# A change to a kernel

A Trainium2 kernel in raw Bass. Each change is traced through the code before it is run; then its result is given, and at the end why.

## The inputs

From the reference program:

~~~python
kernel_name = 'mk_seq_postln_d1_jaxref_r8_4a6538'
_drawn_inputs = setup_inputs
def setup_inputs(seed: int=0):
    np.random.seed(seed)
    _w = jnp.asarray
    def _L0_attn_setup():
        import jax, jax.numpy as jnp
        import numpy as np
        D_MODEL = 128
        NUM_HEADS = 16
        HEAD_DIM = D_MODEL // NUM_HEADS
        MAX_SEQ_LEN = 256
        def _rope_tables(seq_len, head_dim):
            inv_freq = 1.0 / 10000.0 ** (jnp.arange(0, head_dim, 2, dtype=jnp.float32) / head_dim)
            pos = jnp.arange(seq_len, dtype=jnp.float32)
            freqs = jnp.einsum('i,j->ij', pos, inv_freq)
            return (jnp.cos(freqs), jnp.sin(freqs))
        def _apply_rope(x, cos_half, sin_half):
            x_even = x[..., ::2]
            x_odd = x[..., 1::2]
            rot_even = x_even * cos_half - x_odd * sin_half
            rot_odd = x_even * sin_half + x_odd * cos_half
            return jnp.stack([rot_even, rot_odd], axis=-1).reshape(x.shape)
        key = jax.random.key(seed)
        ks = jax.random.split(key, 9)
        B, S = (2, 256)
        glorot = lambda k: jax.random.normal(k, (D_MODEL, D_MODEL), dtype=jnp.float32) * (1.0 / np.sqrt(D_MODEL))
        return {'x': jax.random.normal(ks[0], (B, S, D_MODEL), dtype=jnp.float32), 'wq': glorot(ks[1]), 'bq': jnp.zeros((D_MODEL,), jnp.float32), 'wk': glorot(ks[2]), 'bk': jnp.zeros((D_MODEL,), jnp.float32), 'wv': glorot(ks[3]), 'bv': jnp.zeros((D_MODEL,), jnp.float32), 'wo': glorot(ks[4]), 'bo': jnp.zeros((D_MODEL,), jnp.float32)}
    _L0_attn_in = _L0_attn_setup()
    def _L0_ffn_setup():
        import jax, jax.numpy as jnp
        import numpy as np
        H = 128
        E = 8
        B, S = (4, 256)
        key = jax.random.key(seed)
        k1, k2, k3, k4 = jax.random.split(key, 4)
        x = jax.random.normal(k1, (B, S, H), dtype=jnp.float32)
        wg = jax.random.normal(k2, (H, E), dtype=jnp.float32) * 0.02
        W = jax.random.normal(k3, (E, H, H), dtype=jnp.float32) * 0.02
        b = jax.random.normal(k4, (E, H), dtype=jnp.float32) * 0.02
        return {'x': x, 'wg': wg, 'W': W, 'b': b}
    _L0_ffn_in = _L0_ffn_setup()
    _d = {'L0_attn_x': _L0_attn_in['x'], 'L0_attn_wq': _L0_attn_in['wq'], 'L0_attn_bq': _L0_attn_in['bq'], 'L0_attn_wk': _L0_attn_in['wk'], 'L0_attn_bk': _L0_attn_in['bk'], 'L0_attn_wv': _L0_attn_in['wv'], 'L0_attn_bv': _L0_attn_in['bv'], 'L0_attn_wo': _L0_attn_in['wo'], 'L0_attn_bo': _L0_attn_in['bo'], 'L0_ffn_wg': _L0_ffn_in['wg'], 'L0_ffn_W': _L0_ffn_in['W'], 'L0_ffn_b': _L0_ffn_in['b']}
    _x0 = _d['L0_attn_x']
    _d['L0_attn_x'] = jax.random.normal(jax.random.fold_in(jax.random.key(seed), 1), (16, 256, 128), dtype=_x0.dtype)
    del _x0
    return _d
def setup_inputs(seed=0):
    import zlib
    import numpy as np
    out = dict(_drawn_inputs(seed))
    spreads = {'L0_attn_bq': (0.0, 0.456),
     'L0_attn_bk': (0.0, 0.573),
     'L0_attn_bv': (0.0, 0.1),
     'L0_attn_bo': (0.0, 0.1)}
    factors = {'L0_ffn_b': 8.0}
    for name, (base, spread) in spreads.items():
        noise = np.random.default_rng([zlib.crc32(name.encode()), seed]).standard_normal(out[name].shape)
        drawn = base * np.exp(spread * noise) if base else spread * noise
        out[name] = jnp.asarray(drawn.astype(out[name].dtype))
    for name, factor in factors.items():
        out[name] = (out[name] * factor).astype(out[name].dtype)
    return out
~~~

## The kernel

This version passes the check below. Parts that the changes do not touch are left out, as marked.

~~~python
import numpy as np
import concourse.bass as bass
from concourse import mybir
from contextlib import ExitStack
B, S, D = 16, 256, 128
H, HD = 16, 8
E = 8
TOK_TILES = S // 128
CAPACITY = B * S // E
GROUPS, GH = 4, 4
BLK = 32
NBLK = S // BLK
SCORE_ROWS = GH * 3 * HD
# ... lines 14 to 16 left out
SCALE = float(1.0 / np.sqrt(np.float32(HD)))
V_PITCH, V_ROW = 160, 640
V_WINDOW = [0, 96, 320, 416]
CHUNKS = [[(j, (2 * h, 2 * h + 1))] for j in range(4) for h in range(2)]
CHUNKS += [[(4, (0, 1, 2, 3))], [(5, (0, 1, 2, 3)), (7, (0, 1, 2, 3))], [(6, (0, 1, 2, 3))]]
NCH = len(CHUNKS)
# ... lines 23 to 33 left out
def width(j):
    return S - BLK * j
def parts_of(chunk):
    col, out = 0, []
# ... lines 38 to 42 left out
def columns_of(chunk):
    return sum(width(j) * len(gs) for j, gs in chunk)
def layer_kernel(nc, x, wq, bq, wk, bk, wv, bv, wo, bo, wg, W, b, const, expert_rows, out):
    f32, fr, bf = mybir.dt.float32, mybir.dt.float32r, mybir.dt.bfloat16
    ALU, ACT, AX = mybir.AluOpType, mybir.ActivationFunctionType, mybir.AxisListType
    x_t = x.rearrange("b (n p) d -> b p n d", p=128)
    out_t = out.rearrange("b (n p) d -> b p n d", p=128)
    shape = [B, 2, GROUPS, GH, 3, HD, S]
    plain = nc.dram_tensor("plain_parts", shape, f32, kind="Internal").ap()
    turned = nc.dram_tensor("turned_parts", shape, f32, kind="Internal").ap()
    with ExitStack() as ctx:
# ... lines 54 to 60 left out
        def C(name, rows=slice(0, 128)):
            at, w = CONSTS[name]
            return cst[rows, at:at + w]
        w_in = sb("w_in", [128, 5, 128])
        w_hi, w_lo = sb("w_hi", [128, 5, 128], fr), sb("w_lo", [128, 5, 128], fr)
        bias_rows = sb("bias_rows", [1, 6, 128])
        bias_cols = sb("bias_cols", [128, 5])
# ... lines 68 to 70 left out
        PR = 3
        probs = sb("probs", [128, PR, 512])
# ... lines 73 to 77 left out
        rot_c, rot_s = rot_cs[:, 0], rot_cs[:, 1]
# ... lines 79 to 81 left out
        ident_bf, mask_a_bf, mask_b_bf = sb("ident_bf", [128, 128], bf), sb("mask_a_bf", [128, BLK], bf), sb("mask_b_bf", [128, BLK], bf)
        stacked_r = sb("stacked_r", [128, BLK], fr)
        before_bf, ones_bf = sb("before_bf", [128, 128], bf), sb("ones_bf", [128, 128], bf)
        zero = sb("zero", [128, 1])
        one, minus_half = sb("one", [1, 128]), sb("minus_half", [128, 2])
        x_in = sb("x_in", [128, 2, 128])
        xt_hi = [sb(f"xt_hi{p}", [128, S], fr) for p in range(2)]
        xt_lo = [sb(f"xt_lo{p}", [128, S], fr) for p in range(2)]
        rot = sb("rot", [128, 2, S])
        rot_hi, rot_lo = sb("rot_hi", [128, 2, S], fr), sb("rot_lo", [128, 2, S], fr)
# ... lines 92 to 100 left out
        k_diag = [sb(f"k_diag{p}", [128, GROUPS, GH, S], fr) for p in range(2)]
        q_plain = [sb(f"q_plain{p}", [128, GROUPS, S], fr) for p in range(2)]
# ... lines 103 to 107 left out
        y_sel, y_out = sb("y_sel", [128, 2, 128]), sb("y_out", [128, 2, 128])
# ... lines 109 to 118 left out
        route = sb("route", [128, S], fr)
        ps_a = [pb(f"ps_a{i}", [128, 512]) for i in range(2)]
        ps_b = [pb(f"ps_b{i}", [128, 512]) for i in range(2)]
        ps_pv = pb("ps_pv", [128, 2, S])
        ps_m = pb("ps_m", [128, 2, 512])
        ps_n = pb("ps_n", [128, 512])
# ... lines 125 to 136 left out
        s_ = {n: sem(n) for n in names}
        def after(eng, name, t, per=1, k=0):
            n = t * per + k
            if isinstance(n, int):
                n = min(n, B * per)
                if n <= 0:
                    return
            eng.wait_ge(s_[name], n)
        def parts_free(eng, a):
            after(eng, "a_parts_written", a, PARTS_WRITTEN)
            after(eng, "b_parts_written", a, PARTS_WRITTEN)
        def of_seq(v, t):
            return v[t] if isinstance(t, int) else v[bass.ds(t, 1)].squeeze(0)
        def diag_block(t, g, j):
            return t[:, g, :, :].rearrange("p h x -> p (h x)")[:, j:GH * S:NBLK]
        def is_step(s, first):
            return isinstance(s, int) and s == first
        def has(t):
            return not isinstance(t, int) or 0 <= t < B
        def maxima_at(slot, a, b):
            if slot < NCH - EARLY:
                return (b, slot + EARLY) if has(b) else (None, 0)
            if slot >= SLOTS - EARLY:
                return (a, slot - (SLOTS - EARLY)) if has(a) else (None, 0)
# ... lines 161 to 172 stand in the diff
        Q_HI, Q_LO, K_HI, K_LO = (0, 1), (2,), (1, 2), (0,)
        @block.sync
        def _(sp):
            sp.dma_start(cst[:, :], const).then_inc(s_["tables_loaded"], 16)
            sp.dma_start(x_in[:, :, :], of_seq(x_t, 0)).then_inc(s_["x_loaded"], 16)
            w = s_["w_loaded"]
            for i, a in ((0, wq), (2, wk), (4, wv)):
                sp.dma_start(w_in[:, i, :], a).then_inc(w, 16)
            for i, a in ((0, bq), (2, bk), (4, bv), (5, bo)):
                sp.dma_start(bias_rows[:, i, :], a.rearrange("(o n) -> o n", o=1)).then_inc(w, 16)
            w = s_["late_loaded"]
            sp.dma_start(w_exp[:, :, :], W.rearrange("e f h -> f e h")).then_inc(w, 16)
            sp.dma_start(wo_in[:, :], wo).then_inc(w, 16)
            sp.dma_start(wg_in[:, :], wg).then_inc(w, 16)
# ... lines 187 to 212 stand in the diff
                        sp.nop(nofuse=True)
                        for tau in taus:
                            sp.dma_start(of_seq(dst, a)[qk, :, :, tau].rearrange("g h d x -> (g h) d x"),
# ... lines 216 to 224 left out
                    qp, kp = of_seq(turned, a)[0], of_seq(plain, a)[1]
                    if is_step(s, -1) or is_step(s, 0):
                        sp.wait_ge(s_["start_pool"], 1 + 2 * a)
                    after(sp, "a_ready", a - 2, NCH, NCH)
                    sp.dma_start(k_plain[q][0:SCORE_ROWS, :, :].bitcast(f32), kp.rearrange("g h t d x -> (h t d) g x"))\
                        .then_inc(s_[f"aops_loaded{q}"], 16)
                    for hl in range(GH):
                        sp.dma_start(q_diag[q][24 * hl:24 * hl + 24, :, hl, :].bitcast(f32),
# ... lines 233 to 238 stand in the diff
            def inverse_deviation(mv, rs, n, d):
                after(pool, f"mv{n}_done", d, 2, 2)
                pool.nop(nofuse=True)
                pool.tensor_scalar(rs[:, :], mv[:, :, 1], EPS, None, ALU.add).then_inc(s_[f"ve{n}_done"], 1)
                after(pool, f"ve{n}_done", d, 1, 1)
                pool.tensor_tensor(rs[:, :], rs[:, :], minus_half[:, :], ALU.pow).then_inc(s_[f"rs{n}_done"], 1)
            def output(e):
# ... lines 246 to 249 left out
                for t in range(2):
                    last = pool.tensor_scalar(y_out[:, t, :], z2[:, t, :], mv2[:, t, 0:1], rs2[:, t:t + 1],
                                              ALU.subtract, ALU.mult)
                last.then_inc(s_["out_done"], 1)
                after(pool, "out_done", e, 1, 1)
                pool.nop(nofuse=True)
                pool.dma_start(of_seq(out_t, e), y_out[:, :, :]).then_inc(s_["stored"], 16)
# ... lines 257 to 261 left out
            pool.memset(q_plain[0][:, :, :].bitcast(f32), 0.0).then_inc(s_["start_pool"], 1)
            def start_late():
                pool.memset(q_diag[1][:, :, :, :].bitcast(f32), 0.0)
                pool.memset(k_plain[1][:, :, :].bitcast(f32), 0.0).then_inc(s_["start_pool"], 1)
                pool.memset(seen[:, :], 0.0)
# ... lines 267 to 273 stand in the diff
                    if is_step(s, 2):
                        pool.wait_ge(s_["late_dve"], 4)
                    pool.tensor_tensor(x_bias[:, :, :], x_res[:, :, :],
                                       out_bias[:, :].unsqueeze(1).broadcast_to([128, 2, 128]), ALU.add)\
                        .then_inc(s_["xb_done"], 1)
                    inverse_deviation(mv1, rs1, 1, d)
                if has(a):
                    after(pool, "rothi_done", a, 1, 1)
                    parts_free(pool, a)
                    pool.tensor_tensor(rot_lo[:, :, :], rot[:, :, :], rot_hi[:, :, :].bitcast(f32), ALU.subtract)\
                        .then_inc(s_["rotlo_done"], 1)
                if is_step(s, -1):
                    start_late()
                if has(b):
                    after(pool, "vrows_done", b, 1, 1)
                    after(pool, "pv_ready", b - 2, NCH, NCH)
                    if has(a):
                        after(pool, "rotlo_done", a, 1, 1)
                    elif has(d):
                        after(pool, "rs1_done", d, 1, 1)
                    pool.nop(nofuse=True)
                    for jj in range(4):
                        for hl in range(GH):
                            dst = v_diag[p][BLK * hl:BLK * hl + BLK, jj:NBLK:4, :].rearrange("p t (g c) -> p t g c", c=V_PITCH)
                            src = v_rows[BLK * jj:BLK * jj + BLK, :, :].rearrange("p t (g c) -> p t g c", g=GROUPS)
                            last = pool.tensor_copy(dst[:, :, :, HD * hl:HD * hl + HD], src[:, :, :, HD * hl:HD * hl + HD])
                    last.then_inc(s_["v_done"], 1)
                    after(pool, "v_done", b, 1, 1)
                if has(d):
                    after(pool, "loc_ready", d, 1, 1)
                    for t in range(TOK_TILES):
                        pool.tensor_tensor(seen[:, :], seen[:, :], chosen[:, t, :], ALU.add).then_inc(s_["seen_done"], 1)
# ... lines 306 to 308 left out
            all_steps(pool, step)
            output(B - 1)
# ... lines 311 to 326 stand in the diff
                    last = act.activation(to[32 * g:32 * g + 32, :], ps_pv[rows:rows + 32, g // 2, :], ACT.Copy)
                return last
            act.wait_ge(s_["start_dve"], 1)
# ... lines 330 to 336 stand in the diff
                    if has(c) and 0 <= k < NCH:
                        n = columns_of(CHUNKS[k])
                        after(act, "b_ready", c, NCH, k + 1)
# ... lines 340 to 373 stand in the diff
                        for i in range(4):
                            last = act.activation(max_rows[:, :].rearrange("m (i2 i r) -> m i i2 r", i2=2, i=4)[:, i],
                                                  ps_n[32 * i:32 * i + 32, 0:2 * BLK].rearrange("m (i2 r) -> m i2 r", i2=2),
                                                  ACT.Copy)
                        last.then_inc(s_["maxrows_done"], 1)
# ... lines 379 to 392 left out
        def _(dve):
# ... lines 394 to 397 left out
            for i in (0, 2):
                for t, rows in ((w_in, 128), (bias_rows, 1)):
                    src, dst = (t[0:rows, i + o, :].rearrange("p (m two) -> p m two", two=2) for o in (0, 1))
                    dve.tensor_scalar(dst[:, :, 0], src[:, :, 1], -1.0, None, ALU.mult)
                    last = dve.tensor_copy(dst[:, :, 1], src[:, :, 0])
            last.then_inc(s_["swapped"], 1)
            dve.wait_ge(s_["swapped"], 1)
            dve.tensor_copy(w_hi[:, :, :], w_in[:, :, :]).then_inc(s_["w_split"], 1)
            dve.wait_ge(s_["w_split"], 1)
            dve.tensor_tensor(w_lo[:, :, :], w_in[:, :, :], w_hi[:, :, :].bitcast(f32), ALU.subtract)\
                .then_inc(s_["w_split"], 1)
            dve.wait_ge(s_["bias_ps"], 1)
            dve.tensor_copy(bias_cols[:, :], ps_n[:, 0:5]).then_inc(s_["bias_done"], 1)
# ... lines 411 to 423 stand in the diff
                dve.wait_ge(s_["late_dve"], 2)
                dve.tensor_tensor(we_lo[:, :, :], turned_w, we_hi[:, :, :].bitcast(f32), ALU.subtract)\
# ... lines 426 to 431 stand in the diff
                dve.tensor_copy(route_rows[0:E, :], rows_in[:, :])
                dve.tensor_copy(route_rows[32:33, :], b_row[:, :]).then_inc(s_["late_dve"], 1)
                dve.wait_ge(s_["late_dve"], 5)
                dve.tensor_tensor(route_rows[64:65, :], b_row[:, :], route_rows[32:33, :].bitcast(f32), ALU.subtract)
                dve.tensor_tensor(wg_parts[:, 1, :], wg_in[:, :], wg_parts[:, 0, :].bitcast(f32), ALU.subtract)\
                    .then_inc(s_["late_dve"], 1)
                dve.wait_ge(s_["start_dve"], 2)
                dve.wait_ge(s_["start_act"], 1)
                for p in range(2):
                    for g in range(GROUPS):
                        last = dve.tensor_copy(v_diag[p][:, :, V_PITCH * g + 32:V_PITCH * g + 64],
                                               C("head_cols")[:, 0:32].unsqueeze(1).broadcast_to([128, NBLK, 32]))
                last.then_inc(s_["late_dve"], 1)
# ... lines 445 to 451 left out
            def add_experts(e):
                after(dve, "out_done", e)
                for t in range(2):
                    after(dve, "moe_taken", e, 2, t + 1)
                    after(dve, "gk_done", e, 1, 1)
                    last = dve.scalar_tensor_tensor(out=z2[:, t, :], in0=y_sel[:, t, :], scalar=gate_kept[:, t:t + 1],
                                                    in1=x1[:, t, :], op0=ALU.mult, op1=ALU.add)
# ... lines 459 to 467 stand in the diff
                        if k == 0:
                            after(dve, "widened", t)
                        col = 0
                        for j, gs in CHUNKS[k]:
                            n = len(gs) * width(j)
                            last = dve.tensor_reduce(row_max[:, NBLK - 1 - j, gs[0]:gs[-1] + 1],
                                                     ps_a[k % 2][:, col:col + n].rearrange("p (g x) -> p g x", g=len(gs)),
# ... lines 475 to 484 stand in the diff
                    if slot == 2 and has(d):
                        after(dve, "pv_copied", d, 1, 1)
                        after(dve, "y_ready", d)
                        after(dve, "den_done", d, 1, 1)
# ... lines 489 to 510 stand in the diff
                        dve.tensor_tensor(z1[:, :, :], ps_n[:, 0:2 * 128].rearrange("p (t f) -> p t f", t=2),
                                          x_bias[:, :, :], ALU.add).then_inc(s_["z1_done"], 1)
                        after(dve, "z1_done", d, 1, 1)
                        norm_stats(z1, st1, mv1, 1, d)
                    if slot == 5 and has(d):
                        after(dve, "rs1_done", d, 1, 1)
                        for t in range(2):
                            dve.tensor_scalar(x1[:, t, :], z1[:, t, :], mv1[:, t, 0:1], rs1[:, t:t + 1],
                                              ALU.subtract, ALU.mult).then_inc(s_["x1_done"], 1)
                    if slot == 11 and has(e):
                        norm_stats(z2, st2, mv2, 2, e)
                    if slot == 7 and has(d):
# ... lines 523 to 528 stand in the diff
                            .then_inc(s_["logits_done"], 1)
                        after(dve, "logits_done", d, 1, 1)
                        dve.tensor_reduce(top[:, :], logits[:, :, :], AX.X, ALU.max).then_inc(s_["top_done"], 1)
                        after(dve, "top_done", d, 1, 1)
                        dve.tensor_tensor(below[:, :, :], logits[:, :, :], top[:, :].unsqueeze(2).broadcast_to([128, 2, E]),
                                          ALU.subtract).then_inc(s_["below_done"], 1)
                        after(dve, "below_done", d, 1, 1)
                        dve.scalar_tensor_tensor(out=rank[:, :, :], in0=below[:, :, :], scalar=0.0,
                                                 in1=C("tie").unsqueeze(1).broadcast_to([128, 2, E]),
                                                 op0=ALU.is_ge, op1=ALU.mult).then_inc(s_["rank_done"], 1)
                        after(dve, "rank_done", d, 1, 1)
                        dve.tensor_reduce(first[:, :], rank[:, :, :], AX.X, ALU.max).then_inc(s_["first_done"], 1)
                        after(dve, "first_done", d, 1, 1)
                        after(dve, "seen_done", d, 2)
                        dve.tensor_tensor(chosen[:, :, :], rank[:, :, :], first[:, :].unsqueeze(2).broadcast_to([128, 2, E]),
# ... lines 544 to 549 stand in the diff
                                          row_max[:, :, :].rearrange("p i g -> p (i g)").unsqueeze(2).broadcast_to([128, NBLK * GROUPS, GH]),
                                          C("head_is").unsqueeze(1).broadcast_to([128, NBLK * GROUPS, GH]), ALU.mult)\
# ... lines 552 to 555 left out
                        dve.tensor_tensor(max_parts[:, :, H:2 * H], max_wide[:, :, :], max_parts[:, :, 0:H].bitcast(f32),
                                          ALU.subtract).then_inc(s_["parted"], 1)
                    if slot == 10 and has(d):
                        after(dve, "egate_done", d, 1, 1)
                        dve.tensor_reduce(e_sum[:, :], e_gate[:, :, :], AX.X, ALU.add).then_inc(s_["gate_sum"], 1)
# ... lines 561 to 564 left out
                        dve.scalar_tensor_tensor(out=kept[:, :, :], in0=ps_loc, scalar=float(CAPACITY),
                                                 in1=chosen_f[:, :, :], op0=ALU.is_lt, op1=ALU.mult)\
                            .then_inc(s_["route_done"], 1)
                        after(dve, "route_done", d, 1, 1)
# ... lines 569 to 579 stand in the diff
        @block.tensor
        def _(pe):
            pe.wait_ge(s_["swapped"], 1)
            for i in range(5):
                mm = pe.matmul(ps_n[:, i:i + 1], bias_rows[0:1, i, :], one[0:1, 0:1], start=(i == 0), stop=True, skip_group_check=True)
            mm.then_inc(s_["bias_ps"], 1)
            pe.wait_ge(s_["bias_done"], 1)
            pe.wait_ge(s_["tables_loaded"], 16)
            def start_late():
                pe.wait_ge(s_["late_loaded"], LATE_LOADED)
                pe.wait_ge(s_["roped"], 1)
                for e in range(E):
                    mm = pe.transpose(ps_m[:, e // 4, 128 * (e % 4):128 * (e % 4) + 128], w_exp[:, e, :], C("ident"))
                mm.then_inc(s_["late_pe"], 1)
# ... lines 594 to 609 stand in the diff
                    o = ps_m[:, h, :].rearrange("p (e f) -> p e f", e=4)
                    tok = slice(128 * t, 128 * t + 128)
                    three(o, (x1t_hi[:, tok], x1t_lo[:, tok]), (we_hi[:, 4 * h:4 * h + 4, :], we_lo[:, 4 * h:4 * h + 4, :]),
                          True, False)
                    if h == 0:
                        after(pe, "route_done", d, 1, 1)
                    mm = pe.matmul(ps_m[:, h, :], route[:, tok], route_rows[:, 512 * h:512 * h + 512],
                                   start=False, stop=True, skip_group_check=True)
                mm.then_inc(s_["moe_ready"], 1)
            def masks(dst, chunk, rows, at_end):
                col = 0
                for j, gs in chunk:
                    n = len(gs) * width(j)
                    v = dst[:, col:col + n].rearrange("p (g x) -> p g x", g=len(gs))
                    v = v[:, :, width(j) - BLK:width(j)] if at_end else v[:, :, 0:BLK]
                    mm = pe.matmul(v, ident_bf[:, :], rows[:, :].unsqueeze(1).broadcast_to([128, len(gs), BLK]),
                                   start=False, stop=True, skip_group_check=True)
# ... lines 627 to 633 stand in the diff
                    if has(c) and 0 <= k < NCH:
                        if k == 0:
                            after(pe, f"bops_loaded{q}", half(-1), 80, 80)
                            if is_step(s, 1):
# ... lines 638 to 643 left out
                        masks(ps_b[k % 2], CHUNKS[k], mask_b_bf, False).then_inc(s_["b_ready"], 1)
                    t, k = maxima_at(slot, a, b)
                    if t is not None:
# ... lines 647 to 653 left out
                        masks(ps_a[k % 2], CHUNKS[k], mask_a_bf, True).then_inc(s_["a_ready"], 1)
                    if slot == 11 and has(b):
# ... lines 656 to 658 left out
                        for i in range(NBLK // 4):
                            mm = pe.matmul(ps_n[:, BLK * i:BLK * i + BLK],
# ... lines 661 to 668 stand in the diff
                        if k == 0:
                            after(pe, "v_done", c, 1, 1)
                            after(pe, "pv_copied", c)
                        for j, g, col in parts_of(CHUNKS[k]):
                            mm = pe.matmul(ps_pv[:, g // 2, BLK * j:S], v_diag[q][:, j, V_WINDOW[g]:V_WINDOW[g] + 128],
# ... lines 674 to 702 stand in the diff
                        mm.then_inc(s_["y_ready"], 1)
                    if slot == 7 and has(d):
                        after(pe, "x1_done", d, 2, 2)
                        for t in range(2):
# ... lines 707 to 719 stand in the diff
                            for i, xa in enumerate((x1t_hi, x1t_lo)):
                                mm = pe.matmul(ps_log[:, t], xa[:, 128 * t:128 * t + 128], wg_parts[:, :, :],
                                               start=(t == 0 and i == 0), stop=(i == 1), skip_group_check=True)
                        mm.then_inc(s_["logits_ready"], 1)
                    if slot == 10 and has(d):
                        after(pe, "chosen_done", d, 1, 1)
                        after(pe, "seen_done", d, 2)
                        for t in range(2):
                            terms = [(before_bf, chosen[:, t, :]), (ones_bf, seen[:, :])] + [(ones_bf, chosen[:, 0, :])] * t
                            for i, (l, r) in enumerate(terms):
                                pe.matmul(ps_loc[:, t, :], l[:, :], r, start=(t == 0 and i == 0), stop=(i == len(terms) - 1),
                                          skip_group_check=True)
# ... lines 732 to 739 stand in the diff
    def put(name, v, rows=slice(0, 128)):
# ... lines 741 to 750 left out
    r, col = p % BLK, np.arange(BLK)
# ... lines 752 to 780 left out
~~~

## The check

Each version is built for the chip and then run in the instruction-level simulator with its race detector on. The run must end, and the outputs must be finite and agree with the reference within bounds. A version can fail by a data race, a semaphore race, a deadlock, NaN or inf, wrong values, a read of memory that it has not written, or a refusal by the build. The simulator fills memory that was never written with NaN and refuses most reads of bytes that still belong to an earlier tile.

## Change 1, to the kernel above

~~~diff
--- before.py
+++ after.py
@@ -161,12 +161,12 @@
             return None, 0
         block = ctx.enter_context(nc.Block())
         def all_steps(eng, step):
-            for s in range(-1, 3):
+            for s in range(-2, 3):
                 step(s, s % 2, lambda o: (s + o) // 2)
-            with eng.Fori(0, (B - 4) // 2) as u:
+            with eng.Fori(0, (B - 6) // 2) as u:
                 for k in range(2):
                     step(u * 2 + (3 + k), (3 + k) % 2, lambda o: u + (3 + k + o) // 2)
-            for s in range(B - 1, B + 2):
+            for s in range(B - 3, B + 2):
                 step(s, s % 2, lambda o: (s + o) // 2)
         W_LOADED, LATE_LOADED = 7 * 16, 5 * 16
         PARTS_WRITTEN = 6 * 16
@@ -187,26 +187,14 @@
             sp.dma_start(b_row[:, :], b.rearrange("(o e) f -> o (e f)", o=1)).then_inc(w, 16)
             sp.dma_start(rows_in[:, :], expert_rows).then_inc(w, 16)
             def step(s, p, half):
-                a, b, c, d, e = s + 1, s, s - 1, s - 2, s - 3
+                n, a, b, c, d, e = s + 2, s + 1, s, s - 1, s - 2, s - 3
                 q = 1 - p
-                if has(a) and not is_step(s, -1):
-                    after(sp, "xt_ready", a)
-                    sp.dma_start(x_in[:, :, :], of_seq(x_t, a)).then_inc(s_["x_loaded"], 16)
+                if has(n) and not is_step(s, -2):
+                    after(sp, "xt_ready", n)
+                    sp.dma_start(x_in[:, :, :], of_seq(x_t, n)).then_inc(s_["x_loaded"], 16)
                 if has(d):
                     after(sp, "xb_done", d)
                     sp.dma_start(x_res[:, :, :], of_seq(x_t, d)).then_inc(s_["res_loaded"], 16)
-                if has(b):
-                    if is_step(s, 0) or is_step(s, 1):
-                        sp.wait_ge(s_["start_pool"], 2 + 2 * b)
-                    after(sp, "pv_ready", b - 2, NCH, NCH)
-                    after(sp, "b_parts_written", b, PARTS_WRITTEN, PARTS_WRITTEN)
-                    sp.nop(nofuse=True)
-                    kp, qp = of_seq(turned, b)[1], of_seq(plain, b)[0]
-                    sp.dma_start(q_plain[p][0:SCORE_ROWS, :, :].bitcast(f32), qp.rearrange("g h t d x -> (h t d) g x"))\
-                        .then_inc(s_[f"bops_loaded{p}"], 16)
-                    for hl in range(GH):
-                        sp.dma_start(k_diag[p][24 * hl:24 * hl + 24, :, hl, :].bitcast(f32),
-                                     kp[:, hl].rearrange("g t d x -> (t d) g x")).then_inc(s_[f"bops_loaded{p}"], 16)
                 if has(a):
                     def write(src, dst, qk, taus, name, done):
                         after(sp, done, a, 1, 1)
@@ -233,6 +221,18 @@
                                      qp[:, hl].rearrange("g t d x -> (t d) g x")).then_inc(s_[f"aops_loaded{q}"], 16)
                     write(turn_hi, turned, 1, K_HI, "b_parts_written", "turnhi_done")
                     write(turn_lo, turned, 1, K_LO, "b_parts_written", "turnlo_done")
+                if has(b):
+                    if is_step(s, 0) or is_step(s, 1):
+                        sp.wait_ge(s_["start_pool"], 2 + 2 * b)
+                    after(sp, "pv_ready", b - 2, NCH, NCH)
+                    after(sp, "b_parts_written", b, PARTS_WRITTEN, PARTS_WRITTEN)
+                    sp.nop(nofuse=True)
+                    kp, qp = of_seq(turned, b)[1], of_seq(plain, b)[0]
+                    sp.dma_start(q_plain[p][0:SCORE_ROWS, :, :].bitcast(f32), qp.rearrange("g h t d x -> (h t d) g x"))\
+                        .then_inc(s_[f"bops_loaded{p}"], 16)
+                    for hl in range(GH):
+                        sp.dma_start(k_diag[p][24 * hl:24 * hl + 24, :, hl, :].bitcast(f32),
+                                     kp[:, hl].rearrange("g t d x -> (t d) g x")).then_inc(s_[f"bops_loaded{p}"], 16)
             all_steps(sp, step)
         @block.gpsimd
         def _(pool):
@@ -267,7 +267,7 @@
                 pool.memset(k_diag[1][:, :, :, :].bitcast(f32), 0.0)
                 pool.memset(q_plain[1][:, :, :].bitcast(f32), 0.0).then_inc(s_["start_pool"], 1)
             def step(s, p, half):
-                a, b, c, d, e = s + 1, s, s - 1, s - 2, s - 3
+                n, a, b, c, d, e = s + 2, s + 1, s, s - 1, s - 2, s - 3
                 if has(d):
                     after(pool, "res_loaded", d, 16, 16)
                     after(pool, "z1_done", d)
@@ -311,16 +311,15 @@
             pool.wait_ge(s_["stored"], 16 * B)
         @block.scalar
         def _(act):
-            def start_late():
+            def mark_heads(p):
                 act.wait_ge(s_["tables_loaded"], 16)
-                for p in range(2):
-                    act.wait_ge(s_["start_pool"], 2 + 2 * p)
-                    for g in range(GROUPS):
-                        last = act.activation(
-                            k_diag[p][SCORE_ROWS:128, g, :, :],
-                            C("max_sel", slice(SCORE_ROWS, 128))[:, GH * g:GH * g + GH].unsqueeze(2).broadcast_to([32, GH, S]),
-                            ACT.Copy)
-                    last.then_inc(s_["start_act"], 1)
+                act.wait_ge(s_["start_pool"], 2 + 2 * p)
+                for g in range(GROUPS):
+                    last = act.activation(
+                        k_diag[p][SCORE_ROWS:128, g, :, :],
+                        C("max_sel", slice(SCORE_ROWS, 128))[:, GH * g:GH * g + GH].unsqueeze(2).broadcast_to([32, GH, S]),
+                        ACT.Copy)
+                last.then_inc(s_["start_act"], 1)
             def copy_rows(to, at):
                 for g in range(GROUPS):
                     rows = 64 * (g % 2) + at
@@ -330,7 +329,7 @@
             act.activation(v_diag[1][:, :, :], zero[:, :].unsqueeze(2).broadcast_to([128, NBLK, V_ROW]), ACT.Copy)\
                 .then_inc(s_["start_act"], 1)
             def step(s, p, half):
-                a, b, c, d = s + 1, s, s - 1, s - 2
+                n, a, b, c, d = s + 2, s + 1, s, s - 1, s - 2
                 q = 1 - p
                 for slot in range(SLOTS):
                     k = slot - B_SLOT
@@ -340,34 +339,34 @@
                         after(act, "pv_ready", c, NCH, k + 1 - PR)
                         act.activation(probs[:, k % PR, 0:n], ps_b[k % 2][:, 0:n], ACT.Exp, scale=SCALE)\
                             .then_inc(s_["exp_done"], 1)
-                    if slot == 0 and has(a):
-                        after(act, "xt_ready", a, 1, 1)
-                        after(act, "v_ready", a - 2, 1, 1)
-                        act.activation(xt_hi[q][:, :], ps_n[:, 0:S], ACT.Copy).then_inc(s_["xh_done"], 1)
                     if slot == 0 and has(d):
                         copy_rows(weighted, 0).then_inc(s_["pv_copied"], 1)
                     if slot == 7 and has(d):
                         after(act, "x1t_ready", d, 1, 1)
                         act.activation(x1t_hi[:, :], ps_n[:, 0:S], ACT.Copy).then_inc(s_["x1h_done"], 1)
+                    if slot == 7 and has(n):
+                        after(act, "xt_ready", n, 1, 1)
+                        after(act, "v_ready", n - 2, 1, 1)
+                        act.activation(xt_hi[p][:, :], ps_m[:, 1, 0:S], ACT.Copy).then_inc(s_["xh_done"], 1)
                     if slot == 8 and has(b):
                         after(act, "v_ready", b, 1, 1)
                         after(act, "v_done", b)
                         act.activation(v_rows[:, :, :], ps_m[:, 0, 0:256].rearrange("p (t c) -> p t c", t=2), ACT.Copy)\
                             .then_inc(s_["vrows_done"], 1)
-                    if slot == 5 and has(a):
+                    if slot == 0 and has(a):
                         after(act, "rot_done", a, 1, 1)
                         parts_free(act, a)
                         act.activation(rot_hi[:, :, :], rot[:, :, :], ACT.Copy).then_inc(s_["rothi_done"], 1)
                         act.activation(turn_hi[:, :, :].rearrange("p i (r j) -> p i j r", j=NBLK),
                                        rot[:, :, :].rearrange("p i (j r) -> p i j r", j=NBLK), ACT.Copy)\
                             .then_inc(s_["turnhi_done"], 1)
-                    if slot == 6 and has(a):
+                    if slot == 2 and has(a):
                         after(act, "rotlo_done", a, 1, 1)
                         act.activation(turn_lo[:, :, :].rearrange("p i (r j) -> p i j r", j=NBLK),
                                        rot_lo[:, :, :].bitcast(f32).rearrange("p i (j r) -> p i j r", j=NBLK), ACT.Copy)\
                             .then_inc(s_["turnlo_done"], 1)
-                    if slot == 6 and is_step(s, -1):
-                        start_late()
+                    if slot == 3 and (is_step(s, -1) or is_step(s, 0)):
+                        mark_heads(a)
                     if slot == 11 and has(b):
                         after(act, "ex_ready", b, 1, 1)
                         after(act, "maxrows_loaded", b, 16)
@@ -411,13 +410,6 @@
             dve.wait_ge(s_["bias_done"], 1)
             def start_late():
                 dve.tensor_copy(bv_wide[:, :], bias_cols[:, 4:5].broadcast_to([128, 128])).then_inc(s_["late_dve"], 1)
-                dve.tensor_copy(ident_bf[:, :], C("ident"))
-                dve.tensor_copy(mask_a_bf[:, :], C("mask_a"))
-                dve.tensor_copy(mask_b_bf[:, :], C("mask_b"))
-                dve.tensor_copy(stacked_r[:, :], C("stacked"))
-                dve.tensor_copy(before_bf[:, :], C("before"))
-                dve.memset(ones_bf[:, :], 1.0)
-                dve.memset(route[:, :].bitcast(f32), 1.0)
                 dve.wait_ge(s_["late_pe"], 1)
                 turned_w = ps_m[:, :, :].rearrange("p a (e f) -> p (a e) f", e=4)
                 dve.tensor_copy(we_hi[:, :, :], turned_w).then_inc(s_["late_dve"], 1)
@@ -426,6 +418,13 @@
                     .then_inc(s_["late_dve"], 1)
                 dve.wait_ge(s_["late_pe"], 2)
                 dve.tensor_copy(out_bias[:, :], ps_n[:, 0:128]).then_inc(s_["late_dve"], 1)
+                dve.tensor_copy(ident_bf[:, :], C("ident"))
+                dve.tensor_copy(mask_a_bf[:, :], C("mask_a"))
+                dve.tensor_copy(mask_b_bf[:, :], C("mask_b"))
+                dve.tensor_copy(stacked_r[:, :], C("stacked"))
+                dve.tensor_copy(before_bf[:, :], C("before"))
+                dve.memset(ones_bf[:, :], 1.0)
+                dve.memset(route[:, :].bitcast(f32), 1.0)
                 dve.wait_ge(s_["late_loaded"], LATE_LOADED)
                 dve.tensor_copy(wg_parts[:, 0, :], wg_in[:, :])
                 dve.wait_ge(s_["start_pool"], 2)
@@ -459,9 +458,14 @@
                 last.then_inc(s_["z2_done"], 1)
                 after(dve, "z2_done", e, 1, 1)
             def step(s, p, half):
-                a, b, c, d, e = s + 1, s, s - 1, s - 2, s - 3
+                n, a, b, c, d, e = s + 2, s + 1, s, s - 1, s - 2, s - 3
                 q = 1 - p
                 for slot in range(SLOTS):
+                    if slot in (12, 13) and has(d):
+                        t = slot - 12
+                        after(dve, "moe_ready", d, 2, t + 1)
+                        dve.tensor_reduce(y_sel[:, t, :], ps_m[:, :, :].rearrange("p a (e f) -> p f (a e)", e=4),
+                                          AX.X, ALU.max).then_inc(s_["moe_taken"], 1)
                     t, k = maxima_at(slot, a, b)
                     if t is not None:
                         after(dve, "a_ready", t, NCH, k + 1)
@@ -475,10 +479,6 @@
                                                      AX.X, ALU.max)
                             col += n
                         last.then_inc(s_["a_taken"], 1)
-                    if slot == 0 and has(a):
-                        after(dve, "xh_done", a, 1, 1)
-                        dve.tensor_tensor(xt_lo[q][:, :], ps_n[:, 0:S], xt_hi[q][:, :].bitcast(f32), ALU.subtract)\
-                            .then_inc(s_["xl_done"], 1)
                     if slot == 1 and has(d):
                         after(dve, "sums_copied", d, 1, 1)
                         dve.reciprocal(inv_den[:, :], sums[:, :]).then_inc(s_["den_done"], 1)
@@ -489,22 +489,6 @@
                         dve.tensor_tensor(attn[:, :], weighted[:, :], inv_den[:, :], ALU.mult).then_inc(s_["normed"], 1)
                     if slot == 2 and has(e):
                         add_experts(e)
-                    if slot == 3 and has(a):
-                        after(dve, "qk_ready", a, 1, 1)
-                        for i in range(2):
-                            dve.scalar_tensor_tensor(out=rot_c[:, i, :], in0=ps_m[:, 0, S * i:S * i + S],
-                                                     scalar=bias_cols[:, 2 * i:2 * i + 1], in1=C("cos"),
-                                                     op0=ALU.add, op1=ALU.mult)
-                            last = dve.scalar_tensor_tensor(out=rot_s[:, i, :], in0=ps_m[:, 1, S * i:S * i + S],
-                                                            scalar=bias_cols[:, 2 * i + 1:2 * i + 2], in1=C("sin"),
-                                                            op0=ALU.add, op1=ALU.mult)
-                        last.then_inc(s_["roped"], 1)
-                        after(dve, "roped", a, 1, 1)
-                        after(dve, "rotlo_done", a)
-                        after(dve, "turnhi_done", a)
-                        dve.tensor_tensor(rot[:, :, :], rot_c[:, :, :], rot_s[:, :, :], ALU.add).then_inc(s_["rot_done"], 1)
-                    if slot == 4 and is_step(s, -1):
-                        start_late()
                     if slot == 4 and has(d):
                         after(dve, "y_ready", d, 1, 1)
                         after(dve, "xb_done", d, 1, 1)
@@ -523,6 +507,10 @@
                         after(dve, "x1h_done", d, 1, 1)
                         dve.tensor_tensor(x1t_lo[:, :], ps_n[:, 0:S], x1t_hi[:, :].bitcast(f32), ALU.subtract)\
                             .then_inc(s_["x1l_done"], 1)
+                    if slot == 8 and has(n):
+                        after(dve, "xh_done", n, 1, 1)
+                        dve.tensor_tensor(xt_lo[p][:, :], ps_m[:, 1, 0:S], xt_hi[p][:, :].bitcast(f32), ALU.subtract)\
+                            .then_inc(s_["xl_done"], 1)
                     if slot == 9 and has(d):
                         after(dve, "logits_ready", d, 1, 1)
                         dve.tensor_reduce(logits[:, :, :], ps_log.rearrange("p t w e -> p t e w"), AX.X, ALU.add)\
@@ -544,6 +532,22 @@
                                           ALU.is_equal)
                         dve.tensor_tensor(chosen_f[:, :, :], rank[:, :, :], first[:, :].unsqueeze(2).broadcast_to([128, 2, E]),
                                           ALU.is_equal).then_inc(s_["chosen_done"], 1)
+                    if slot == 10 and has(n):
+                        after(dve, "qk_ready", n, 1, 1)
+                        for i in range(2):
+                            dve.scalar_tensor_tensor(out=rot_c[:, i, :], in0=ps_m[:, 0, S * i:S * i + S],
+                                                     scalar=bias_cols[:, 2 * i:2 * i + 1], in1=C("cos"),
+                                                     op0=ALU.add, op1=ALU.mult)
+                            last = dve.scalar_tensor_tensor(out=rot_s[:, i, :], in0=ps_m[:, 1, S * i:S * i + S],
+                                                            scalar=bias_cols[:, 2 * i + 1:2 * i + 2], in1=C("sin"),
+                                                            op0=ALU.add, op1=ALU.mult)
+                        last.then_inc(s_["roped"], 1)
+                        after(dve, "roped", n, 1, 1)
+                        after(dve, "rotlo_done", n)
+                        after(dve, "turnhi_done", n)
+                        dve.tensor_tensor(rot[:, :, :], rot_c[:, :, :], rot_s[:, :, :], ALU.add).then_inc(s_["rot_done"], 1)
+                    if slot == 10 and is_step(s, -2):
+                        start_late()
                     if slot == 10 and has(b):
                         after(dve, "a_taken", b, NCH, NCH)
                         dve.tensor_tensor(max_wide[:, :, :].rearrange("p i (g h) -> p (i g) h", g=GROUPS),
@@ -569,11 +573,6 @@
                         dve.tensor_reduce(n_kept[:, :], kept[:, :, :], AX.X, ALU.add).then_inc(s_["nkept_done"], 1)
                         after(dve, "nkept_done", d, 1, 1)
                         dve.tensor_tensor(gate_kept[:, :], n_kept[:, :], gate[:, :], ALU.mult).then_inc(s_["gk_done"], 1)
-                    if slot in (12, 13) and has(d):
-                        t = slot - 12
-                        after(dve, "moe_ready", d, 2, t + 1)
-                        dve.tensor_reduce(y_sel[:, t, :], ps_m[:, :, :].rearrange("p a (e f) -> p f (a e)", e=4),
-                                          AX.X, ALU.max).then_inc(s_["moe_taken"], 1)
             all_steps(dve, step)
             add_experts(B - 1)
             norm_stats(z2, st2, mv2, 2, B - 1)
@@ -594,16 +593,18 @@
                 pe.wait_ge(s_["late_dve"], 1)
                 pe.matmul(ps_n[:, 0:128], bv_wide[:, :], wo_in[:, :], start=True, stop=False)
                 pe.matmul(ps_n[:, 0:128], one[0:1, :], bias_rows[0:1, 5, :], start=False, stop=True).then_inc(s_["late_pe"], 1)
-                pe.wait_ge(s_["late_dve"], 7)
+                pe.wait_ge(s_["late_dve"], 4)
             def three(out, st, mv, start, stop):
                 (sh, sl), (mh, ml) = st, mv
                 pe.matmul(out, sh, mh, start=start, stop=False, skip_group_check=True)
                 pe.matmul(out, sh, ml, start=False, stop=False, skip_group_check=True)
                 return pe.matmul(out, sl, mh, start=False, stop=stop, skip_group_check=True)
-            def experts(d, b, t):
+            def experts(d, n, t):
                 if t == 0:
-                    if has(b):
-                        after(pe, "vrows_done", b, 1, 1)
+                    if has(n):
+                        after(pe, "roped", n, 1, 1)
+                    else:
+                        after(pe, "vrows_done", d + 2)
                 else:
                     after(pe, "moe_taken", d, 2, 1)
                 for h in range(2):
@@ -627,7 +628,7 @@
                     col += n
                 return mm
             def step(s, p, half):
-                a, b, c, d = s + 1, s, s - 1, s - 2
+                n, a, b, c, d = s + 2, s + 1, s, s - 1, s - 2
                 q = 1 - p
                 for slot in range(SLOTS):
                     k = slot - B_SLOT
@@ -661,8 +662,8 @@
                                            max_parts[:, 4 * i:4 * i + 4, :].rearrange("p i m -> p (i m)"), stacked_r[:, :],
                                            start=(i == 0), stop=True, skip_group_check=True)
                         mm.then_inc(s_["ex_ready"], 1)
-                    if slot == 11 and has(d):
-                        experts(d, b, 0)
+                    if slot == 12 and has(d):
+                        experts(d, n, 0)
                     k = slot - PV_SLOT
                     if has(c) and 0 <= k < NCH:
                         after(pe, "exp_done", c, NCH, k + 1)
@@ -674,29 +675,9 @@
                                            probs[:, k % PR, col:col + width(j)], start=(j == 0 and g == 0),
                                            stop=(k == NCH - 1), skip_group_check=True)
                         mm.then_inc(s_["pv_ready"], 1)
-                    if slot == 0 and has(a):
-                        after(pe, "x_loaded", a, 16, 16)
-                        after(pe, "maxrows_done", b)
-                        for t in range(2):
-                            mm = pe.transpose(ps_n[:, 128 * t:128 * t + 128], x_in[:, t, :], C("ident"))
-                        mm.then_inc(s_["xt_ready"], 1)
-                    if slot == 2 and has(a):
-                        after(pe, "xl_done", a, 1, 1)
-                        after(pe, "moe_taken", d - 1, 2, 2)
-                        after(pe, "vrows_done", b)
-                        if is_step(s, -1):
-                            pe.wait_ge(s_["w_split"], 2)
-                        for i in range(2):
-                            for o in range(2):
-                                mm = three(ps_m[:, o, S * i:S * i + S], (w_hi[:, 2 * i + o, :], w_lo[:, 2 * i + o, :]),
-                                           (xt_hi[q][:, :], xt_lo[q][:, :]), i == 0, i == 1)
-                        mm.then_inc(s_["qk_ready"], 1)
-                    if slot == 4 and is_step(s, -1):
-                        start_late()
                     if slot == 4 and has(d):
                         after(pe, "normed", d, 1, 1)
-                        if has(a):
-                            after(pe, "xl_done", a, 1, 1)
+                        after(pe, "maxrows_done", b)
                         for t in range(2):
                             mm = pe.matmul(ps_n[:, 128 * t:128 * t + 128], attn[:, 128 * t:128 * t + 128], wo_in[:, :],
                                            start=(t == 0), stop=True, skip_group_check=True)
@@ -707,13 +688,33 @@
                             mm = pe.transpose(ps_n[:, 128 * t:128 * t + 128], x1[:, t, :], C("ident"))
                         mm.then_inc(s_["x1t_ready"], 1)
                     if slot == 6 and has(b):
-                        if has(a):
-                            after(pe, "roped", a, 1, 1)
+                        after(pe, "moe_taken", d - 1, 2, 2)
                         for t in range(2):
                             tok = slice(128 * t, 128 * t + 128)
                             mm = three(ps_m[:, 0, tok], (xt_hi[p][:, tok], xt_lo[p][:, tok]),
                                        (w_hi[:, 4, :], w_lo[:, 4, :]), t == 0, t == 1)
                         mm.then_inc(s_["v_ready"], 1)
+                    if slot == 6 and has(n):
+                        after(pe, "x_loaded", n, 16, 16)
+                        after(pe, "moe_taken", d - 1, 2, 2)
+                        for t in range(2):
+                            mm = pe.transpose(ps_m[:, 1, 128 * t:128 * t + 128], x_in[:, t, :], C("ident"))
+                        mm.then_inc(s_["xt_ready"], 1)
+                    if slot == 9 and has(n):
+                        after(pe, "xl_done", n, 1, 1)
+                        if has(b):
+                            after(pe, "vrows_done", b, 1, 1)
+                        if is_step(s, -2):
+                            pe.wait_ge(s_["w_split"], 2)
+                        for i in range(2):
+                            for o in range(2):
+                                mm = three(ps_m[:, o, S * i:S * i + S], (w_hi[:, 2 * i + o, :], w_lo[:, 2 * i + o, :]),
+                                           (xt_hi[p][:, :], xt_lo[p][:, :]), i == 0, i == 1)
+                        mm.then_inc(s_["qk_ready"], 1)
+                    if slot == 10 and is_step(s, -2):
+                        start_late()
+                    if slot == 11 and is_step(s, -1):
+                        pe.wait_ge(s_["late_dve"], 7)
                     if slot == 8 and has(d):
                         after(pe, "x1l_done", d, 1, 1)
                         for t in range(2):
@@ -732,8 +733,8 @@
                         for t in range(2):
                             mm = pe.transpose(ps_route[:, 128 * t:128 * t + 128], chosen_f[:, t, :], C("ident"))
                         mm.then_inc(s_["loc_ready"], 1)
-                    if slot == 12 and has(d):
-                        experts(d, b, 1)
+                    if slot == 13 and has(d):
+                        experts(d, n, 1)
             all_steps(pe, step)
 def constants():
     c = np.zeros((128, NCONST), np.float32)
~~~

### Trace

1. Hunks in order.
- all_steps: static -2..2, Fori of (16-6)/2 = 5 trips covering s = 3..12, then static 13..17.
- sp: `x_in` is now loaded for n = s+2, and the loads of `q_plain`/`k_diag` move after the writes of a.
- pool: names n.
- act: `mark_heads(p)` replaces `start_late`; xt_hi moves to slot 7 reading `ps_m[:, 1]`; rot_hi/turn_hi move to slot 0 and turn_lo to slot 2.
- dve: constant copies come later in `start_late`; y_sel goes ahead of the maxima; xt_lo at slot 8 and rope at slot 10, both for n.
- pe: `late_dve` wait split 4/7; experts at slots 12/13; x transposes at slot 6 in `ps_m` bank 1; QK at slot 9; new waits.

2. Step coverage. The x stage needs n = 0..15, so s = -2..13, which the static steps and the loop cover. In the loop n = 5..14, all valid. s = -2 has parity 0, so sequence 0 uses xt_hi[0], and b = 0 at s = 0 also reads index p = 0. Coverage is sound.

3. Does the sp reorder make the `b_parts_written` wait ambiguous? At step s the writes of a precede the wait for (b+1)*96. Those writes wait for `rothi_done`, `turnhi_done` and so on of a. Their producers first ran `parts_free(…, a)`, which waits for a*96 = (b+1)*96. All of b's increments have landed before any of a's begin, and `parts_free` closes it.

4. `mark_heads(a)` runs at s = -1 (a = 0, start_pool 2) and s = 0 (a = 1, start_pool 4). Pool runs its `start_late` at s = -1, so both waits can be met. `start_act` still gets two increments from it.

5. Late constants. PE waits `late_dve` 4 at s = -2, which covers the reads of `ps_m` and `ps_n`. The masks need count 7, awaited at slot 11 of s = -1, after that slot's maxima. SLOTS and EARLY are left out, so whether a maximum at slot 11 of s = -1 uses `ident_bf` cannot be settled from the printed lines.

6. Names. The diff adds a step variable `n = s + 2` on every engine. Is n reassigned inside any step before its new uses? On act, the exp block in the slot loop holds `n = columns_of(CHUNKS[k])`. On dve, the maxima block holds `n = len(gs) * width(j)`. Both are bodies of `step`, not of a nested function, so they rebind the same local variable. On pe the only such assignment printed is in `masks`, a separate function, so pe keeps n = s+2.

7. DVE by hand, s = -2: n = 0, a = -1, b = -2. `maxima_at` returns None at every slot, n stays 0, xl_done becomes 1 at slot 8, and rope runs at slot 10. For s = -1: n = 1, a = 0, b = -1. With b absent, the low slots return None. Maxima of a run only from SLOTS-EARLY. Could that be at or before slot 8? DVE reads row_max of b at slot 10 after `a_taken` of b reaches NCH, so the next sequence's maxima, which overwrite row_max, must start later. So xl_done reaches 2 and roped 2.

8. DVE at s = 0: n = 2, a = 1, b = 0, has(b) true. Slots from 0 up take `maxima_at` = (b, slot + EARLY) while slot < NCH - EARLY, with NCH = 8+3 = 11. Each executes `n = len(gs) * width(j)`. Possible values: for j = 0..3 with two groups, 512, 448, 384, 320; j = 4 with four groups, 4*128 = 512; the j = 5, 7 chunk ends at 4*32 = 128; j = 6 gives 4*64 = 256. The smallest is 128. At slot 8, `if slot == 8 and has(n)` therefore asks has(128) or more. n is a Python int, and `0 <= t < B` with B = 16 is False. The `xl_done` increment for sequence 2 is never emitted. `if slot == 10 and has(n)` is skipped the same way, so `roped` stays at 2.

9. The waiter is PE at s = 0, n = 2 (unchanged). Slot 6 transposes x for n = 2 (x_loaded 48, supplied by sp, whose step prints no reassignment of n). Slot 9 runs `after(pe, "xl_done", n, 1, 1)`, a wait for 3. Total increments before it: 2. Could a later DVE step supply the third? At s = 1, b = 1 gives maxima from slot 0 again, and n is again at least 128 by slot 8. In the Fori body the slots execute the same Python assignment, so n is an int there as well. At s = 13..15 b is valid, so the same happens; at s = 16, 17 has(n) is false anyway. xl_done never passes 2.

10. Act has the same fault a step later. At s = 0, c = -1, so the exp block is skipped and xt_hi for n = 2 is copied. At s = 1, c = 0, and the exp block sets n to a column count before slot 7 as long as B_SLOT is at most 7; its value is left out. The copy for n = 3 would be skipped. This only adds to the stop of step 9.

11. Could something fail before that stop? `ps_m` bank 1 at s = -1 slot 6 is written after `late_dve` 4, so DVE has finished the earlier tiles. At s = 0, slot 6 writes `ps_m` bank 0 after rope of n = 1. No direct wait names roped 2 there; the order must come through the `a_taken` waits of the maxima, in the omitted lines of the PE maxima block. DVE itself waits `roped` before its later `a_taken` increments, so such a wait would carry the order. No certain race is visible.

12. Two later concerns. In `experts`, `after(pe, "vrows_done", d + 2)` at s = 14 asks for 14, which excludes b = 14; the exp_done waits could carry that order. Act at slot 2 waits for `rotlo_done` a, behind pool's wait for slot 4 of DVE, which depends on the omitted PV_SLOT minus B_SLOT. At s = 0 d is absent, so this second wait is harmless there, and both come after the stop at s = 0.

13. Weighing. The rebinding of n is certain on every schedule: PE stands at step 0, slot 9, on xl_done >= 3 with only two increments ever issued, and with PE stopped the other engines run out of work too. Nothing in it gives the builder an illegal operand. The possible concerns of steps 5, 11 and 12 are less certain, and only those of 5 and 11 could come earlier. The forecast is a hang.

Verdict before the run: it deadlocks (chance of passing: 2 in 100).

### Result

The version deadlocked.

~~~text
DeadlockException: Deadlock detected!
simulate(): machine quiescent with 9 timeline(s) still parked — deadlock:
  The program has branches, so an instruction said to be still to come may never run.
  Core 0: PE is stuck at I-2798 (EventSemaphore, just before kernel.py:599): xl_done (Sem129) is 2 and must be >= 3. Everything found on this core that adds to it has run; DVE I-1790 (TensorTensor, kernel.py:512) is the last in program order.
  Core 0: DVE is stuck at I-1830 (EventSemaphore, just before kernel.py:477): a_ready (Sem114) is 11 and must be >= 12. PE I-2818 (Matmult, kernel.py:626) would add 1, but comes 18 instructions after I-2798, where PE is stuck; 76 more instructions would add to it.
  Core 0: SP is stuck at I-153 (EventSemaphore, just before kernel.py:203): rothi_done (Sem169) is 2 and must be >= 3. ACT I-1144 (Activation, kernel.py:359) would add 1, but comes 6 instructions after I-1135, where ACT is stuck; 5 more instructions would add to it.
  Core 0: PL is stuck at I-653 (EventSemaphore, just before kernel.py:283): rothi_done (Sem169) is 2 and must be >= 3. ACT I-1144 (Activation, kernel.py:359) would add 1, but comes 6 instructions after I-1135, where ACT is stuck; 5 more instructions would add to it.
  Core 0: ACT is stuck at I-1135 (Activation, kernel.py:374): ex_ready (Sem121) is 0 and must be >= 1
~~~

## Trying a fix

Steps 8 and 9 found it: PE needs xl_done 3, while DVE's rebound n stops it at 2. Renaming both counts, including step 10's on ACT, supplies it and keeps n = s + 2. Step 12's vrows_done wait, one short at s = 14, is also raised.

~~~diff
--- before.py
+++ after.py
@@ -335,8 +335,8 @@
                     k = slot - B_SLOT
                     if has(c) and 0 <= k < NCH:
-                        n = columns_of(CHUNKS[k])
+                        cols = columns_of(CHUNKS[k])
                         after(act, "b_ready", c, NCH, k + 1)
                         after(act, "pv_ready", c, NCH, k + 1 - PR)
-                        act.activation(probs[:, k % PR, 0:n], ps_b[k % 2][:, 0:n], ACT.Exp, scale=SCALE)\
+                        act.activation(probs[:, k % PR, 0:cols], ps_b[k % 2][:, 0:cols], ACT.Exp, scale=SCALE)\
                             .then_inc(s_["exp_done"], 1)
                     if slot == 0 and has(d):
@@ -474,9 +474,9 @@
                         col = 0
                         for j, gs in CHUNKS[k]:
-                            n = len(gs) * width(j)
+                            cols = len(gs) * width(j)
                             last = dve.tensor_reduce(row_max[:, NBLK - 1 - j, gs[0]:gs[-1] + 1],
-                                                     ps_a[k % 2][:, col:col + n].rearrange("p (g x) -> p g x", g=len(gs)),
+                                                     ps_a[k % 2][:, col:col + cols].rearrange("p (g x) -> p g x", g=len(gs)),
                                                      AX.X, ALU.max)
-                            col += n
+                            col += cols
                         last.then_inc(s_["a_taken"], 1)
                     if slot == 1 and has(d):
@@ -605,5 +605,5 @@
                         after(pe, "roped", n, 1, 1)
                     else:
-                        after(pe, "vrows_done", d + 2)
+                        after(pe, "vrows_done", d + 2, 1, 1)
                 else:
                     after(pe, "moe_taken", d, 2, 1)
~~~

With n intact, DVE issues xl_done and roped and ACT issues xh_done for every n up to 15. The raised wait asks for 15 at s = 14, which ACT supplies at slot 8. The main risk is a hidden stop from s = 2 on: ACT's slot 2 wait on rotlo_done depends on pool and DVE slot 4, hence on the unprinted PV_SLOT and B_SLOT. A lag of two slots would suffice, so a pass is likelier. Chance of passing: 72 in 100.

The patched version deadlocked.

~~~text
DeadlockException: Deadlock detected!
simulate(): machine quiescent with 14 timeline(s) still parked — deadlock:
  Core 0: DVE waits for PE, PE waits for ACT, ACT waits for PL, PL waits for DVE.
  The program has branches, so an instruction said to be still to come may never run.
  Core 0: DVE is stuck at I-1919 (EventSemaphore, just before kernel.py:495): y_ready (Sem117) is 0 and must be >= 1. PE I-3137 (Matmult, kernel.py:682) would add 1, but comes 4 instructions after I-3132, where PE is stuck; 7 more instructions would add to it.
  Core 0: PE is stuck at I-3132 (Matmult, kernel.py:674): exp_done (Sem124) is 12 and must be >= 13. ACT I-1213 (Activation, kernel.py:340) would add 1, but comes 2 instructions after I-1210, where ACT is stuck; 75 more instructions would add to it.
[cut]
~~~

### A second try, on top of the first

The first fault is gone; a cycle that it hid, foreseen in step 12, now shows. The message is cut after DVE and PE, but its first line names the ring. At s = 2, DVE's slot 4 needs y_ready 1. PE precedes it by the PV product needing exp_done 13: sequence 0's eleven plus k = 0 and k = 1. ACT has issued 12; its slot 2 turn_lo copy likely waits for rotlo_done. Pool emits that only after inverse_deviation, which needs mv1_done from DVE's slot 4. Change 1 moved the copy from slot 6 to slot 2, ahead of the k = 1 exponential. A repair must put it after every exponential that PE needs before y. Slot 4 does: its own exponential comes first, and the copy stays earlier than before.

~~~diff
--- before.py
+++ after.py
@@ -361,5 +361,5 @@
                                        rot[:, :, :].rearrange("p i (j r) -> p i j r", j=NBLK), ACT.Copy)\
                             .then_inc(s_["turnhi_done"], 1)
-                    if slot == 2 and has(a):
+                    if slot == 4 and has(a):
                         after(act, "rotlo_done", a, 1, 1)
                         act.activation(turn_lo[:, :, :].rearrange("p i (r j) -> p i j r", j=NBLK),
~~~

ACT now issues the exponentials of slots 3 and 4 before it waits. PE can then reach y, DVE mv1_done and pool rotlo_done, so the ring opens. The slot 4 exponential needs only scores that PE makes before its y product. Later users of turn_lo, the sp writes and the first maxima loads, come after it without a new cycle in the printed lines. The remaining risk is a race or stop in the loop or tail, not yet reached. Chance of passing: 80 in 100.

The patched version passed the check.

The run bears out that the stop lay in where ACT's copy stood, and the program ends within bounds; the patched version was not run on a chip. The fault is cured. Given up is part of the earlier `turn_lo` copy: slot 4, not 2. The try did not derive that slot 4 suffices, and `B_SLOT` and `PV_SLOT` are left out, but the message supports it. With 12 exponentials issued before ACT's slot 2 copy, k = 1 comes in slot 3, and PE's last product for y stands only 4 instructions behind the one stuck on `exp_done` 13. The try's "must" is too strong: Pool's `rot_lo` ahead of its d block would also take DVE's slot 4 out of the ring. The raised `vrows_done` wait, untested alone, is not proven needed.

## Why change 1 failed

The rule of the first fault is Python scoping while the kernel is traced: an assignment in a step's body rebinds that step's variable. Before the change n held only the column count in those two steps, so rebinding it harmed nothing.

The second rule is that of in-order engines: a wait holds back everything behind it in its stream, and a ring of such waits across engines never opens. At slot 6 the `turn_lo` copy had stood behind the exponentials that lead to y.

A chip would hang too: the instruction is absent from the program, and the Trainium skill's page on debugging hangs lists unsatisfiable semaphore waits as a cause.

The trace in hindsight. The forecast was right, and steps 6 to 9 decided it. A detail of step 5 is off: the mask copies come before the fifth `late_dve` increment, so the masks need a count of 5, and 7 is merely what PE awaits. Step 5's doubt has an answer in print: at slot 9 of s = -1 PE waits for `xl_done` of n = 1, which DVE raises after its whole `start_late`, so a maximum at slot 10 or later finds the constants written.

The failing version reached slot 9 of s = 0 with no race reported before it. Step 10 rested on the unseen `B_SLOT`; ACT stopped at `ex_ready` before that place.

Of step 12's two concerns, the wait for `rotlo_done` proved real: it stopped the first patched version at s = 2. The other, the `vrows_done` count at s = 14, was raised before any run reached it, so no run shows whether the lower count would have raced.

To carry over. When a change adds a variable to a step function, search each engine's step function for another assignment to that name, and, where guards use it, count the increments that they still emit against the waits on other engines. When a change moves a wait to an earlier slot, follow what that wait needs back through the other engines and see whether any of it lies behind the wait.
